# A change to a kernel

A Trainium2 kernel in raw Bass. Each change is traced through the code before it is run; then its result is given, and at the end why.

## The inputs

The reference program's inputs, by name, type and shape:

~~~text
L0_attn_x: float32 [4, 1024, 256]
L0_attn_W_theta: float32 [64, 256]
L0_attn_W_phi: float32 [64, 256]
L0_attn_W_g: float32 [256, 256]
L0_ffn_ln1_w: float32 [256]
L0_ffn_ln2_w: float32 [256]
L0_ffn_wqkv: float32 [384, 256]
L0_ffn_wo: float32 [256, 256]
L0_ffn_gate_w: float32 [8, 256]
L0_ffn_w13: float32 [8, 1024, 256]
L0_ffn_w2: float32 [8, 256, 512]
~~~

## The kernel

This version passes the check below. Parts that the changes do not touch are left out, as marked.

~~~python
import itertools
from collections import deque
from contextlib import ExitStack
import numpy as np
import concourse.bass as bass
from concourse import mybir
F32 = mybir.dt.float32
BF16 = mybir.dt.bfloat16
I32 = mybir.dt.int32
U32 = mybir.dt.uint32
ALU = mybir.AluOpType
ACT = mybir.ActivationFunctionType
AX = mybir.AxisListType
P = 128
NBATCH, SEQ, D = 4, 1024, 256
KD = D // P
TPB = SEQ // P
NTILE = NBATCH * TPB
LATENT = 64
NH, NKV, HD = 16, 4, 16
GRP = NH // NKV
QK = (NH + NKV) * HD
QKV = (NH + 2 * NKV) * HD
NE, TOPK, FFN = 8, 2, 512
KF = FFN // P
EPS = 1e-5
CH = 512
QR = SEQ // CH
TPR = CH // P
THETA = 10000.0
HK = NKV * HD // 2
KPARTS = (3, 2, 1)
STACK = sum(KPARTS) * HD
NMAX = 2
NPACK = 1 + GRP
MASKED = -1e38
NSTACK = 3
GROUPS = ((0,), (1,), (2,), (3,))
RW = D + 2
NOWHERE = 1 << 20
PAD_BLOCKS = 4
NBLK, NYOUT, NLABEL = 4, 3, 8
NSLOT, NGATED = 4, 4
LAST = len(GROUPS) - 1
HB = P // 2
def split_rows():
    blocks, left = [], [0]
    for gi, g in enumerate(GROUPS):
        n = left[-1] + TOPK * len(g) * SEQ
        blocks.append(-(-((n + NE * (HB - 1)) // HB) // 2) if gi == LAST else -(-(n - NE * (P - 1)) // P))
        left.append(n - blocks[-1] * P)
    return blocks, left[:-1]
NB, LEFT = split_rows()
NLEFT = max(LEFT) // P
assert all(n in (0, NLEFT * P) for n in LEFT)
MOST = 16
assert all(LEFT[gi] + len(g) * SEQ <= MOST * P for gi, g in enumerate(GROUPS))
STAGED = sum(NB[:2])
HALVES = (LEFT[LAST] + TOPK * len(GROUPS[LAST]) * SEQ + NE * (HB - 1)) // HB
SURE = -(-(LEFT[LAST] + TOPK * len(GROUPS[LAST]) * SEQ - NE * HB) // P)
NMIXED = NB[LAST] - SURE
NHALF = 2 * NMIXED
EARLIEST = sum(NB[:LAST]) - NMIXED + 2
WORK = [(gi, c) for gi in range(LAST) for c in range(NB[gi])] + [(LAST, c) for c in range(SURE)]
for i in range(NMIXED):
    WORK.insert(EARLIEST + 2 * i, (LAST, SURE + i))
MIXED_BLOCKS = range(EARLIEST, EARLIEST + 2 * NMIXED, 2)
HEAD_GROUPS = [(b, g) for b in range(NBATCH) for g in range(NKV)]
def max_units(r):
    if r:
        return [(jj, hh, 1, CH, (jj + 1) * P) for jj in range(TPR) for hh in range(GRP)]
    units = []
    for jj in range(TPR):
        w = (jj + 1) * P
        nh = GRP if jj < 2 else 2
        units += [(jj, h0, nh, w if jj < 2 else CH, w) for h0 in range(0, GRP, nh)]
    return units
def max_banks(r, u):
    return 1 if not r and max_units(r)[u][0] == 0 else 2
def heads_in(r, kt):
    n = min(GRP, CH // (CH - max(kt * P - r * CH, 0)))
    return n, range(0, GRP, n)
KEYS = ((0, 1, 2, 3), (4, 0, 5, 1, 6, 2, 7, 3))
ROOMY = (NBATCH - 1) * NKV * sum(map(len, KEYS))
def probs_of(m):
    return m % 3 if m < ROOMY else m % 2
def probs_before(m):
    return [n for n in range(max(m - 3, 0), m) if probs_of(n) == probs_of(m)][-1:]
def all_scored(b, g, r, kt):
    return ("score", b, g, r, kt, heads_in(r, kt)[1][-1])
RSQRT_STEPS = 11
NORM1_STEPS, NORM2_STEPS, NORM3_STEPS = RSQRT_STEPS + 2, RSQRT_STEPS + 5, RSQRT_STEPS + 1
HALF = TPB // 2
def gram_steps(b):
    return KD if b else TPB
PROJECT_DUE = ((-900, -800), (-2, 24), (8, 36), (20, 48))
def route_steps(gi):
    return 14, 3 + 1 + 3 + 2 * (gi > 0) + 4 + (12 if gi == LAST else 13) + 6 + 14 * (gi > 0), 3 + 7 * (gi == LAST)
def scatter_steps(gi):
    return new_rows(gi) + [("scatter", gi, TOPK, c) for c in range(NLEFT * (gi > 0))]
def new_rows(gi):
    return [("scatter", gi, s, c) for s in range(TOPK) for c in range(len(GROUPS[gi]) * TPB)]
LATENCY, COLD, FIRST_ROWS = 0.05, 0.1, 4.0
TURN, LIKE = 0.1, (2.0, 0.1)
DRAIN = {"PE": 0.15, "DVE": 0.08, "ACT": 0.11, "POOL": 0.04, "SP": 0.1}
LANDING = {"load_x": 7.0, "x1_store": 5.0, "x1_load": 6.0, "split_store": 3.2, "stack": 3.5, "maxT": 2.0, "pack": 3.0, "recip_store": 3.5, "spread": 8.0, "base_store": 4.0,
           "fill": 6.0, "carry": 7.0, "w13": 8.0, "w2": 8.0, "scatter": 4.5, "fetch": 5.0, "down": 3.5}
WORK_OF = {
    "weights": (("SP", 8.5),), "pair": (("PE", 1.9), ("ACT", 0.5)), "prepare": (("DVE", 2.0),),
    "load_x": (("SP", 1.0),), "stats": (("DVE", 0.33),), "aggr": (("DVE", 0.07),), "norm1": (("DVE", 0.08),), "xn": (("ACT", 0.49),),
    "xnT": (("PE", 0.44), ("ACT", 0.49)), "square": (("PE", 1.8), ("ACT", 0.49)), "x1": (("PE", 1.77), ("DVE", 0.61)),
    "stats2": (("DVE", 0.34),), "aggr2": (("DVE", 0.07),), "norm2": (("DVE", 0.08),), "h": (("ACT", 0.49),), "hT": (("PE", 0.44), ("ACT", 0.49)),
    "v": (("PE", 1.9), ("ACT", 0.55)), "gate_wo": (("PE", 0.5), ("ACT", 0.2)), "gate_h": (("DVE", 0.13),), "k_mm": (("PE", 1.75), ("DVE", 2.03)), "q1_mm": (("PE", 1.75),), "q2_mm": (("PE", 1.75), ("DVE", 2.4)),
    "split_store": (("SP", 0.6),), "stack": (("SP", 1.25),), "maxT": (("PE", 0.15), ("DVE", 0.52), ("SP", 1.2)),
    "mask": (("POOL", 0.6),), "pack": (("SP", 3.1),), "recip": (("DVE", 0.46),), "recip_store": (("SP", 0.6),), "spread": (("SP", 2.5),),
    "norm": (("POOL", 2.3),), "xhat": (("ACT", 0.49),), "wo": (("PE", 0.9), ("DVE", 0.35)), "square_sum": (("ACT", 0.41),), "base": (("POOL", 0.62),), "base_store": (("SP", 0.6),), "x1_store": (("SP", 1.2),), "x1_load": (("SP", 1.2),),
    "norm3": (("DVE", 0.08),), "h2": (("ACT", 0.4),), "fold": (("ACT", 1.04),),
    "gate": (("DVE", 0.13),), "route": (("DVE", 0.11),), "rank": (("PE", 0.2), ("DVE", 0.3)), "weight": (("DVE", 0.1),),
    "wexp": (("ACT", 0.11),), "scatter": (("POOL", 1.3),), "carry": (("SP", 0.6),), "ids": (("POOL", 0.4),), "fill": (("SP", 0.6),), "w13": (("SP", 0.6),), "w2": (("SP", 0.6),),
    "fetch": (("SP", 0.6),), "label": (("POOL", 0.2),), "blockT": (("PE", 0.23), ("DVE", 0.4)), "gatedT": (("PE", 0.44), ("ACT", 0.49)), "stage_even": (("ACT", 0.97),), "stage_odd": (("DVE", 0.68),), "down_even": (("ACT", 0.97),), "down_odd": (("DVE", 0.68),),
    "down": (("PE", 1.73), ("DVE", 0.4), ("POOL", 1.6))}
def work_of(step):
    stage, *at = step
    if stage == "gram":
        took = ("PE", 0.865 * TPB / gram_steps(at[0]))
        return (took, ("ACT", 0.49)) if at[1] == gram_steps(at[0]) - 1 else (took,)
    if stage == "split":
        b, c, u, i = at
        return ((("DVE", 0.6) if not b else ("POOL", 1.22), ("ACT", 0.53), ("POOL", 1.13), ("ACT", 0.53), ("DVE", 0.6) if not b else ("POOL", 1.13))[i],)
    if stage == "max":
        b, g, r, u = at
        jj, h0, nh, pitch, w = max_units(r)[u]
        columns = CH + w if r else nh * w
        return ("PE", (columns + P * nh * (not r)) / 2400 + 0.01), ("DVE", (0.17 if r else 0.07) + columns / 960)
    if stage in ("score", "pv"):
        b, g, r, kt = at[:4]
        w = CH - max(kt * P - r * CH, 0)
        if stage == "score":
            n = heads_in(r, kt)[0]
            return ("PE", n * w / 2400 + 0.01), ("ACT", 0.06 + n * w / 1200)
        last = kt == KEYS[r][-1]
        return (("PE", 0.03 + w / 600), ("ACT", 0.49)) if last else (("PE", 0.03 + w / 600),)
    if stage == "up":
        took = 1.72 if at[0] < STAGED else 1.87 if mixed(at[0]) else 1.82
        return (("PE", took), ("DVE", 0.6)) if at[1] else (("PE", took), ("ACT", 0.49), ("DVE", 0.6))
    if stage == "down" and mixed(at[0]):
        return ("PE", 1.85), ("DVE", 0.4), ("POOL", 1.6 if adds(at[0] + 1) - adds(at[0]) == 1 else 5.1)
    return WORK_OF[stage]
def mixed(w):
    return w in MIXED_BLOCKS
def mixed_before(w):
    return sum(v < w for v in MIXED_BLOCKS)
COPIES = [(w, i) for w in range(STAGED, len(WORK)) for i in range(2 if mixed(w) else 1)]
def copies_of(w):
    return [n for n, (v, _) in enumerate(COPIES) if v == w]
def adds(n):
    return n + mixed_before(n) - (mixed_before(n) == NMIXED and HALVES % 2)
ENGINES = ("PE", "DVE", "ACT", "POOL", "SP")
RING = 7
IN_RING = ("pair", "xnT", "gram", "square", "x1", "hT", "v", "k_mm", "q1_mm", "q2_mm", "max", "maxT", "score", "wo", "gate_wo", "rank",
           "blockT", "up", "gatedT", "down")
WARM, WINDOW, WARM_TOOK, WARM_FROM = 0.8, 3.4, 0.22, 5.0
SPACING = 3.5
AHEAD = {"DVE": 1.7, "ACT": 1.9}
def plan():
    orders, steps, place = {e: [] for e in ENGINES}, [], {}
# ... lines 167 to 172 left out
    NEVER = 1e9
    worked = deque()
    def chunk(b, g, r):
        return (b * NKV + g) * QR + r
    def chunk_at(m):
        return m // QR // NKV, m // QR % NKV, m % QR
    pvs = [("pv", b, g, r, kt) for b, g in HEAD_GROUPS for r in range(QR) for kt in KEYS[r]]
    pv_at = {step: m for m, step in enumerate(pvs)}
    def through(b, g):
        return [all_scored(b, g, QR - 1, last_kt[-1]), ("max", b, g, QR - 1, len(max_units(QR - 1)) - 1)]
    def gated_free(w):
        if w < STAGED:
            return [("gatedT", w - 2)] if w > 1 else [pvs[ROOMY - 1]]
        return [("down", w - NGATED)] if w - NGATED >= STAGED else [("gatedT", STAGED - 2)]
    def in_order(step):
        stage, b, i = step
        first = HALF // 2 if stage == "hT" else HALF
        return [(stage, b, i - 1)] if i == first else []
# ... lines 191 to 237 left out
        if stage in ("k_mm", "q1_mm", "q2_mm"):
# ... lines 239 to 307 left out
        if stage in ("rank", "wexp"):
# ... lines 309 to 341 left out
        if stage in ("stage_even", "stage_odd"):
# ... lines 343 to 345 left out
        if stage in ("down_even", "down_odd"):
# ... lines 347 to 352 left out
    FILLS = [("fill", i) for i in range(-(-NB[LAST] // PAD_BLOCKS))]
    def spread_over(first, last, steps):
        for i, step in enumerate(steps):
            yield first + (last - first) * i / max(len(steps) - 1, 1), step
    KTS = sum((r + 1) * TPR for r in range(QR))
    WHOLE = NKV * KTS
# ... lines 359 to 364 left out
        steps += [(2, ("gram", b, i)) for i in range(gram_steps(b))] + [(2, ("square", b, i)) for i in range(2)]
# ... lines 366 to 374 left out
    def close(b):
        steps = [("gate_h", b)] + [("xhat", b, j) for j in range(TPB)]
        for j in range(TPB):
            steps += [("wo", b, j), ("square_sum", b, j)]
        steps += [("norm3", b, i) for i in range(NORM3_STEPS)]
        return steps + [("gate", b)] + [("h2", b, j) for j in range(TPB)]
    def route(gi):
        hot = route_steps(gi)[0]
        return [("route", gi, i) for i in range(hot)] + [("wexp", gi), ("rank", gi)] + [("route", gi, i) for i in range(hot, sum(route_steps(gi)))]
    def sent(gi):
        steps = []
        for step in scatter_steps(gi):
            steps += [("weight", gi, step[2])] * (step[3] == 0 and step[2] < TOPK) + [step]
        return steps
    def scores():
        for n, (b, g) in enumerate(HEAD_GROUPS):
            at = n * KTS
            for r in range(QR):
                for kt in KEYS[r]:
                    for hh in heads_in(r, kt)[1]:
                        yield at, ("score", b, g, r, kt, hh)
                    at += 1
    def masks():
        for b, g in HEAD_GROUPS:
            for r in range(QR):
                for kt in [kt for kt in KEYS[r] if kt >= r * TPR]:
                    yield pv_at["pv", b, g, r, kt], ("mask", b, g, r, kt)
    def maxima():
        for n, (b, g) in enumerate(HEAD_GROUPS):
            steps = [s for r in range(QR) for s in [("max", b, g, r, u) for u in range(len(max_units(r)))] + [("maxT", b, g, r)]]
            first = len(max_units(0)) + 1 if n == 0 else 0
            yield from spread_over(-KTS, -KTS + 2, steps[:first])
            yield from spread_over((n - 1) * KTS + KTS * (n == 0), (n - 1) * KTS + 10, steps[first:])
    def stacks():
        for n, (b, g) in enumerate(HEAD_GROUPS):
            yield from spread_over((n - 1) * KTS - 6, (n - 1) * KTS, [("stack", b, g, c, qp) for c in range(QR) for qp in range(len(KPARTS))])
    def experts():
        n, steps = len(WORK), [("blockT", 0)]
        for w in range(n + 1):
            steps += [("up", w, 0)] * (w < n) + [("gatedT", w - 1)] * (0 < w <= STAGED or mixed(w - 1)) + [("blockT", w + 1)] * (w + 1 < n)
            steps += [("up", w, 1)] * (w < n) + [("down", w - 1)] * (w > 0)
        return [(LATER + i, s) for i, s in enumerate(steps)]
    LATER = 1e5
    END = NBATCH * WHOLE
# ... lines 419 to 431 left out
    for stage in ("recip", "recip_store", "spread", "norm"):
        streams.append((iter([((b * KD + k + 1) * 2 * KTS + 3, (stage, b, k)) for b in range(NBATCH) for k in range(KD)]), False))
    for gi, g in enumerate(GROUPS):
        at = (g[-1] + 1) * WHOLE
        streams += [(spread_over(at + 12, at + 60, route(gi)), False), (iter([(LATER + 100 * (gi == LAST) if step[0] == "scatter" else at + 30, step) for step in sent(gi)]), False)]
    for b in range(NBATCH):
# ... lines 438 to 442 left out
        for i in range(5):
            streams.append((spread_over(last - 8, last + 4, [("split", b, c, u, i) for c in range(QR) for u in range(3)]), False))
        streams.append((spread_over(last - 6, last + 6, [("split_store", b, c, u) for c in range(QR) for u in range(3)]), False))
        at = (b + 1) * WHOLE
        streams.append((spread_over(at, at + 12, close(b)), False))
        streams.append((spread_over(at, at + 8, [("base", b, j) for j in range(TPB)]), False))
    per_batch = {"load_x": 1, "x1_store": 1, "x1_load": 1, "stats": TPB, "aggr": TPB, "norm1": 2 * NORM1_STEPS, "xn": TPB, "xnT": TPB // 2, "gram": 0, "square": 2, "x1": TPB // 2,
                 "stats2": TPB, "aggr2": TPB, "norm2": 2 * NORM2_STEPS, "h": TPB, "hT": TPB // 2, "v": 2, "k_mm": QR, "q1_mm": QR, "q2_mm": QR,
                 "split": 15 * QR, "split_store": 3 * QR, "xhat": TPB, "wo": TPB, "base": TPB, "square_sum": TPB, "norm3": NORM3_STEPS, "h2": TPB,
                 "gate": 1, "gate_h": 1}
    streams, lazy = [s for s, _ in streams], [late for _, late in streams]
    def seat(step):
        n = max_banks(*step[3:]) if step[0] == "max" else KD if step[:2] == ("gram", 0) else 1
        at = min(range(RING - n + 1), key=lambda i: max(empty[i:i + n]))
        return at, n
    def ready_at(step):
        ready = 0.0
        for s in needs(step):
            if s not in done:
                return None
            ready = max(ready, done[s] + LATENCY)
        return ready
    def keep_warm(until):
        while True:
            at = clock["PE"]
            while worked and worked[0][1] < until - WINDOW:
                worked.popleft()
# ... lines 470 to 472 left out
            free = [i for i in range(RING) if empty[i] + LATENCY <= at]
            if not free:
                return
            step = ("warm", count.get("warm", 0))
            count["warm"] = step[1] + 1
            orders["PE"].append(step)
            steps.append(step)
            place[step] = free[0], 1
            clock["PE"] = at + WARM_TOOK
            worked.append((at, clock["PE"]))
    heads = [next(s, None) for s in streams]
    known = [None] * len(streams)
    progress, now, sent_at, quartered = -1000.0, 0.0, 0.0, False
    while any(heads) or any(q for e in ENGINES for q in pending[e].values()):
        best = None
        picks = {}
        for engine in ENGINES:
# ... lines 490 to 506 left out
                if step[0] == "gram" and count.get("gram", 0) < sum(gram_steps(b) for b in range(step[1])) or (
                        len(step) > 1 and count.get(step[0], 0) < per_batch.get(step[0], 0) * step[1]):
# ... lines 509 to 530 left out
        for engine, pick in picks.items():
            if best is None or pick[1] < best[1][1]:
                best = engine, pick
        engine, (_, start, n, due, step, i) = best
        chain = work_of(step)
# ... lines 536 to 545 left out
        orders[engine].append(step)
        in_ring = step[0] in IN_RING
        if i == 0:
            steps.append(step)
            count[step[0]] = count.get(step[0], 0) + 1
            heads[n], known[n] = next(streams[n], None), None
            if in_ring and not (step[0] == "gram" and step[2]):
                place[step] = seat(step)
                for k in range(place[step][0], sum(place[step])):
# ... lines 555 to 557 left out
        else:
            pending[engine][step[0]].pop(0)
            backlog[engine] -= chain[i][1]
        if i + 1 < len(chain):
            following = chain[i + 1][0]
            queue = pending[following].setdefault(step[0], [])
            queue.append((end + DRAIN[engine] + LATENCY, min(due, 0.0) if due >= LATER else due, step, i + 1))
            if step[0] == "up":
                queue.sort(key=lambda part: part[2])
            backlog[following] += chain[i + 1][1]
        else:
            done[step] = end + DRAIN[engine] + (FIRST_ROWS if step == ("load_x", 0) else LANDING.get(step[0], 0.0))
        if in_ring and engine in ("DVE", "ACT") and all(e not in ("DVE", "ACT") for e, _ in chain[i + 1:]):
            for s in [("gram", step[1], 0)] if step[0] == "gram" else [step, ("q1_mm", *step[1:])] if step[0] == "q2_mm" else [step]:
                for k in range(place[s][0], sum(place[s])):
                    empty[k] = end + DRAIN[engine]
    assert not any(heads)
    return orders, steps, place
class Queue:
    def __init__(self, engine, sem):
        self.engine, self.sem, self.passed = engine, sem, {}
    def wait_ge(self, name, n):
        if n > self.passed.get(name, 0):
            self.passed[name] = n
            self.engine.wait_ge(self.sem[name], n)
def slot(name, depth, m, parts=1):
    return f"{name}{m % depth}", 16 * parts * (m // depth + 1)
def mega_kernel(nc, x, wtheta, wphi, wgT, ln1, ln2, wqkvT, wo, woT, gateT, w13T, w2T,
                rope_q, rope_k, eye, tri, ids, out):
    with ExitStack() as ctx:
        orders, steps, place = plan()
        nth, last = {}, {}
        for step in steps:
            last[step[0]] = nth[step] = last.get(step[0], 0) + 1
        def sb(name, shape, dt=F32):
            return ctx.enter_context(nc.sbuf_tensor(name, shape, dt))[:]
        def carve(mem, sizes):
            at, views = 0, []
            for n in sizes:
                views.append(mem[:, at:at + n])
                at += n
            assert at <= mem.shape[1], (at, mem.shape)
            return views
        def grid(view, a):
            return view.rearrange("p (a b) -> p a b", a=a)
# ... lines 603 to 606 left out
        xn, xnT = [grid(v, TPB) for v in sets[0:2]], [grid(v, KD) for v in sets[2:4]]
        h, hT = xn, xnT
        gram, gw, mix = grid(gram_f, KD), grid(gw_f, KD), grid(mix_f, KD)
# ... lines 610 to 640 left out
        ident = sb("ident", [P, P])
# ... lines 642 to 644 left out
        before = sb("before", [P, P], BF16)
# ... lines 646 to 676 left out
        def gated_of(w):
            return gated[w % 2] if w < STAGED else (gated + gatedT)[w % NGATED]
# ... lines 679 to 693 left out
        def masked(w):
            n = (CH + w) // 2
            return bass.AP(masking.tensor, masking.offset + CH - (n - P) - P, [masking.ap[0], [P, 2], [1, n]])
        def hot(gi):
            return routing[gi][4].bitcast(BF16)[:, 0:len(GROUPS[gi]) * TPB * NE]
        def places(gi):
            nt = len(GROUPS[gi]) * TPB
            wk, wts = routing[gi][6], routing[gi][5]
            return (wk[:, 0:nt], wk[:, nt:2 * nt], routing[gi][9][:, 0:NLEFT]), (wts[:, 0:nt], wts[:, nt:2 * nt])
        psum = ctx.enter_context(nc.psum_tensor("psum", [P, 8 * CH], F32))[:]
        bank = [psum[:, i * CH:(i + 1) * CH] for i in range(8)]
        pv_bank = bank[7]
        assert all(len(g) == 1 for g in GROUPS)
        emptied = {
            "pair": lambda s: ("pair_out", 1), "xnT": lambda s: ("xnT_out", nth[s]), "gram": lambda s: ("gram_out", s[1] + 1),
            "square": lambda s: ("square_out", nth[s]), "x1": lambda s: ("x1", nth[s]), "hT": lambda s: ("hT_out", nth[s]),
            "v": lambda s: ("v_out", 2 * nth[s]), "k_mm": lambda s: ("rope", 7 * nth[s] - 4), "q1_mm": lambda s: ("rope", 7 * nth[s]),
            "q2_mm": lambda s: ("rope", 7 * nth[s]), "max": lambda s: ("max", nth[s]), "maxT": lambda s: ("neg", 2 * nth[s]),
            "score": lambda s: ("exp", nth[s]), "wo": lambda s: ("x2", nth[s]), "gate_wo": lambda s: ("gate_wo", KD),
            "rank": lambda s: ("rank_out", 2 * nth[s]), "blockT": lambda s: ("blockT_out", nth[s]),
            "up": lambda s: ("gated", nth[s]), "gatedT": lambda s: ("gatedT_out", nth[s]), "down": lambda s: ("y", nth[s])}
        turn, free = {}, {}
        for step in steps:
            if step in place:
                at, n = place[step]
                turn[step] = psum[:, at * CH:(at + n) * CH], [free[i] for i in range(at, at + n) if i in free]
                if step[0] != "warm":
                    for i in range(at, at + n):
                        free[i] = emptied[step[0]](step)
        def gram_parts(b):
            return grid(turn["gram", b, 0][0], KD)[:, :, 0:D]
        recips = nc.dram_tensor("recips", [NBATCH * KD, 2 * QR, GRP, CH], F32, kind="Internal").ap()
        parts = [nc.dram_tensor(f"qk_parts{b}", [3, QR, QK, CH], BF16, kind="Internal").ap() for b in range(NBATCH)]
        rows = [nc.dram_tensor(f"routed{i}", [n * P + (LEFT + [0])[i + 1], RW], F32, kind="Internal").ap() for i, n in enumerate(NB)]
# ... lines 728 to 731 left out
        def kview(w):
            return w.rearrange("(k p) n -> p k n", p=P)
        def q_rows(b, qp, c):
            return parts[b][qp, c, 0:NH * HD, :].rearrange("(i g h) t -> g i (h t)", g=NKV, h=GRP)
# ... lines 736 to 747 left out
        sem = {n: ctx.enter_context(nc.semaphore(n)) for n in names}
        def buffer_loaded(q, b, g, r):
            n = b * NKV + g
            for c in range(r + 1):
                q.wait_ge(f"stack{n % NSTACK}_{c}", 16 * 2 * len(KPARTS) * (n // NSTACK + 1))
        def stack_read(q, b, g):
            q.wait_ge("score_mm", nth[all_scored(b, g, QR - 1, KEYS[-1][-1])])
            q.wait_ge("max_mm", nth["max", b, g, QR - 1, len(max_units(QR - 1)) - 1])
        def attention_done(q):
            q.wait_ge("pv_mm", last["pv"])
            stack_read(q, *HEAD_GROUPS[-1])
        def landed(q, name, depth, n):
            for m in range(max(n - depth, 0), n):
                q.wait_ge(*slot(name, depth, m))
        def split_unit(b, c, u):
            return (b * QR + c) * 3 + u
        def chunk(b, g, r):
            return (b * NKV + g) * QR + r
        def scatters(gi):
            return sum(len(scatter_steps(i)) for i in range(gi + 1))
        def rows_sent(gi):
            return scatters(gi - 1) + len(new_rows(gi))
        def routed(gi, part):
            n = sum(sum(route_steps(i)) for i in range(gi))
            first, second, third = route_steps(gi)
            return n + {"hot": first, "places": first + second, "all": first + second + third}[part]
        block = ctx.enter_context(nc.Block())
        @block.sync
        def _(e):
            q = Queue(e, sem)
            def load_x(b):
                for i in range(2):
                    half = slice(i * TPB // 2, (i + 1) * TPB // 2)
                    q.wait_ge(f"x_half{i}", 16 * b)
                    if b > 1:
                        q.wait_ge("x1_store", 32 * (b - 1))
                        q.wait_ge("h", TPB * (b - 1))
                    e.dma_start(x1[b % 2][:, half], x_v[b][:, half]).then_inc(sem[f"x_half{i}"], 16)
            load_x(0)
            e.dma_start(ident, eye).then_inc(sem["load_eye"], 16)
            e.dma_start(wt_f, wtheta).then_inc(sem["load_latent"], 16)
            e.dma_start(wp_f, wphi).then_inc(sem["load_latent"], 16)
# ... lines 790 to 800 left out
            def projected():
                q.wait_ge("square_mm", last["square"])
                q.wait_ge("v_mm", last["v"])
                q.wait_ge("q2_mm", last["q2_mm"])
                q.wait_ge("split_lo", last["k_mm"] * 3)
                q.wait_ge("rope", 7 * last["k_mm"])
                landed(q, "split_store", 4, last["k_mm"] * 3)
                q.wait_ge("x1_store", 32 * NBATCH)
            for step in orders["SP"]:
# ... lines 810 to 833 left out
                elif stage == "stack":
# ... lines 835 to 838 left out
                    if n >= NSTACK:
                        stack_read(q, *HEAD_GROUPS[n - NSTACK])
                    e.dma_start(s[to:to + nk * HD, c, GRP, :], parts[b][0:nk, c, NH * HD + g:QK:NKV, :].rearrange("s i t -> i s t")).then_inc(landing, 16)
                    e.dma_start(s[to:to + nk * HD, c, 0:GRP, :].rearrange("p h t -> p (h t)"),
                                q_rows(b, qp, c)[g].unsqueeze(1).broadcast_to([HD, nk, GRP * CH])).then_inc(landing, 16)
# ... lines 844 to 888 left out
                elif stage == "fill":
# ... lines 890 to 893 left out
                    q.wait_ge("set", 2)
                    e.dma_start(to, pad.unsqueeze(1).broadcast_to([P, to.shape[1], RW])).then_inc(sem[f"pad_store{m % 2}"], 16)
                elif stage == "carry":
                    gi, = at
# ... lines 898 to 928 left out
            def setting():
                nonlocal made
                q.wait_ge("set", made)
                made += 1
# ... lines 933 to 1045 left out
        def _(e):
            q = Queue(e, sem)
            for step in orders["ACT"]:
                stage, *at = step
                if stage == "pair":
                    q.wait_ge("pair_mm", 1)
                    e.activation(pairT, grid(turn[step][0], KD), ACT.Copy, scale=float(D) ** -0.5).then_inc(sem["pair_out"], 1)
                elif stage == "xn":
                    b, j = at
# ... lines 1055 to 1058 left out
                    o = b % 2
                    e.activation(xn[o][:, j], x1[o][:, j], ACT.Identity, bias=rt[:, o, 4, j:j + 1], scale=rt[:, o, 0, j:j + 1]).then_inc(sem["xn"], 1)
                elif stage == "h":
                    b, j = at
                    o = b % 2
                    q.wait_ge("norm2", NORM2_STEPS * (2 * b + j // HALF + 1))
                    q.wait_ge("gram_mm", nth["gram", b, gram_steps(b) - 1])
                    q.wait_ge("xnT_mm", TPB // 2 * (b + 1))
                    e.activation(h[o][:, j], x1[o][:, j], ACT.Identity, bias=shifts[:, b, 1, j:j + 1], scale=scales[:, b, 1, j:j + 1]).then_inc(sem["h"], 1)
# ... lines 1068 to 1075 left out
                elif stage == "h2":
# ... lines 1077 to 1079 left out
                    q.wait_ge("base", nth[step])
                    e.activation(hr, hr, ACT.Copy, scale=rstd2[:, j:j + 1]).then_inc(sem["h2"], 1)
                elif stage == "fold":
                    k, ex = at
                    w = w13_s[:, k, ex * 2 * FFN:(ex + 1) * 2 * FFN]
                    q.wait_ge(*slot("w13_load", 4, nth[step] - 1))
                    q.wait_ge("load_ln2", 16)
                    e.activation(w, w, ACT.Copy, scale=ln2_s[:, k:k + 1]).then_inc(sem["w13"], 1)
                elif stage == "square_sum":
                    b, j = at
                    q.wait_ge("x2", nth[step])
                    q.wait_ge("norm3", NORM3_STEPS * (b - 1) + 1)
                    e.activation(attnT.bitcast(BF16)[:, 0, j * D:(j + 1) * D], hrow[:, j, 0:D], ACT.Square, accum_out=sumsq[:, j:j + 1]).then_inc(sem["square_sum"], 1)
                elif stage == "xnT":
                    b, c = at
                    q.wait_ge("xnT_mm", nth[step])
                    if b > 1:
                        q.wait_ge("v_mm", 2 * (b - 1))
                        q.wait_ge("q2_mm", QR * (b - 1))
                    e.activation(xnT[b % 2][:, :, 2 * c * P:(2 * c + 2) * P], grid(turn[step][0], KD), ACT.Copy).then_inc(sem["xnT_out"], 1)
                elif stage == "gram" and at[1] == gram_steps(at[0]) - 1:
                    q.wait_ge("gram_mm", nth[step])
                    e.activation(gram, gram_parts(at[0]), ACT.Copy).then_inc(sem["gram_out"], 1)
                elif stage == "square":
                    q.wait_ge("square_mm", nth[step])
                    e.activation((gw, mix)[at[1]], grid(turn[step][0], KD), ACT.Copy).then_inc(sem["square_out"], 1)
                elif stage == "hT":
                    b, c = at
                    q.wait_ge("hT_mm", nth[step])
                    q.wait_ge("x1_mm", TPB // 2 * (b + 1))
                    e.activation(hT[b % 2][:, :, 2 * c * P:(2 * c + 2) * P], grid(turn[step][0], KD), ACT.Copy).then_inc(sem["hT_out"], 1)
                elif stage == "v":
                    b, c = at
                    tiles = slice(c * HALF, (c + 1) * HALF)
                    got = turn[step][0][:, 0:HALF * (NKV * HD + NE)].rearrange("p (t c) -> p t c", t=HALF)
                    q.wait_ge("v_mm", nth[step])
                    q.wait_ge("set", 3)
                    e.activation(v1[:, b, tiles, :, 0:HD], got[:, :, 0:NKV * HD].rearrange("p t (g c) -> p t g c", g=NKV), ACT.Copy).then_inc(sem["v_out"], 1)
                    e.activation(early[:, b, tiles], got[:, :, NKV * HD:], ACT.Copy).then_inc(sem["v_out"], 1)
                elif stage == "gate_wo":
                    q.wait_ge("gate_wo_mm", 1)
                    q.wait_ge("load_wo", 32)
                    for k in range(KD):
                        e.activation(wo_s[:, k, 0:NE], turn[step][0][:, k * NE:(k + 1) * NE], ACT.Copy).then_inc(sem["gate_wo"], 1)
                elif stage == "split" and at[3] in (1, 3):
                    b, c, u, i = at
                    m, n = split_unit(b, c, u), (2 * HK, P, P)[u]
                    if i == 1:
                        q.wait_ge("split_sum", m + 1)
                        q.wait_ge(*slot("split_store", 4, m - 2))
                        e.activation(splits[m % 2][0:n, 0], qk32[m % 2][0:n], ACT.Copy).then_inc(sem["split_hi"], 1)
                    else:
                        q.wait_ge("split_res", m + 1)
                        e.activation(splits[m % 2][0:n, 1], qres[m % 2][0:n], ACT.Copy).then_inc(sem["split_mid"], 1)
                elif stage == "score":
                    b, g, r, kt, hh = at
# ... lines 1136 to 1140 left out
                elif stage == "pv":
                    b, g, r, kt = at
                    if kt == KEYS[r][-1]:
                        m = chunk(b, g, r)
                        q.wait_ge("pv_mm", nth[step])
                        q.wait_ge(*slot("pack", 2, m - 2, NPACK))
                        e.activation(heads_out[m % 2], pv_bank, ACT.Copy).then_inc(sem["pv_out"], 1)
                elif stage == "wexp":
                    gi, = at
# ... lines 1150 to 1163 left out
                elif stage == "gatedT":
# ... lines 1165 to 1169 left out
                    q.wait_ge("pv_mm", ROOMY)
                    e.activation(gatedT[w % 2] if w < STAGED else mixedT[mixed_before(w) % 2], turn[step][0], ACT.Copy).then_inc(sem["gatedT_out"], 1)
                elif stage == "stage_even":
                    n, = at
                    w, i = COPIES[n]
                    gi, c = WORK[w]
                    q.wait_ge("w13", KD * NE)
                    q.wait_ge("route", routed(gi, "all"))
                    attention_done(q)
                    if n >= NSLOT:
                        q.wait_ge("up_mm", 2 * (COPIES[n - NSLOT][0] + 1))
                    of = bexp_half[0:1, 2 * mixed_before(w) + i:2 * mixed_before(w) + i + 1] if mixed(w) else bexp[gi][0:1, c:c + 1]
                    at_w = e.value_load(of, min_val=0, max_val=(NE - 1) * 2 * FFN)
                    e.activation(slots[n % NSLOT][:, 0], w13_s[:, 0, bass.ds(at_w, 2 * FFN)], ACT.Copy).then_inc(sem["stage_even"], 1)
                elif stage == "down_even":
                    w, = at
                    q.wait_ge("route", routed(LAST, "all"))
                    attention_done(q)
                    q.wait_ge("square_sum", NTILE)
# ... lines 1189 to 1191 left out
                    at_w = e.value_load(bexp_half[0:1, 2 * mixed_before(w) + 0:2 * mixed_before(w) + 1], min_val=0, max_val=(NE - 1) * 2 * FFN)
                    e.activation(w2_slots[2 * (mixed_before(w) % 2) + 0], w2_mem[:, bass.ds(at_w, KF * D)], ACT.Copy).then_inc(sem["down_even"], 1)
        @block.vector
        def _(e):
            q = Queue(e, sem)
            made = {}
            def in_chain(name):
                q.wait_ge(name, made.get(name, 0))
                made[name] = made.get(name, 0) + 1
# ... lines 1201 to 1218 left out
            def norm1(b):
                q.wait_ge("xn", TPB * (b - 1))
                for half in range(2):
                    s, m = (v[:, b % 2][:, :, half * HALF:(half + 1) * HALF] for v in (rt, mv.rearrange("p s t c -> p s c t")))
                    q.wait_ge("aggr", TPB * b + HALF * (half + 1))
                    in_chain("norm1")
                    e.tensor_scalar(s[:, 1], m[:, 1], EPS, None, ALU.add).then_inc(sem["norm1"], 1)
                    yield
                    yield from rsqrt("norm1", s[:, 0], s[:, 1], s[:, 2], s[:, 3])
                    in_chain("norm1")
                    e.scalar_tensor_tensor(s[:, 4], m[:, 0], -1.0, s[:, 0], ALU.mult, ALU.mult).then_inc(sem["norm1"], 1)
                    yield
            def norm2(b):
                q.wait_ge("xn", TPB * (b + 1))
                for half in range(2):
                    s, m, scale, shift = (v[:, :, half * HALF:(half + 1) * HALF] for v in (
# ... lines 1235 to 1253 left out
            def norm3(b):
                q.wait_ge("square_sum", TPB * (b + 1))
                q.wait_ge("h2", TPB * b)
                t = rt[:, 2]
                in_chain("norm3")
                e.tensor_scalar(t[:, 1], sumsq, 1.0 / D, EPS, ALU.mult, ALU.add).then_inc(sem["norm3"], 1)
                yield
                yield from rsqrt("norm3", rstd2, t[:, 1], t[:, 2], t[:, 3])
# ... lines 1262 to 1274 left out
                def by_expert(v):
                    return v.unsqueeze(1).broadcast_to([P, nt, NE])
                def by_row(v):
                    return v.unsqueeze(2).broadcast_to([P, nt, NE])
# ... lines 1279 to 1439 left out
                    def of_left(v):
                        return v.unsqueeze(1).broadcast_to([P, NLEFT, NE])
# ... lines 1442 to 1524 left out
            def go_on(make, *key):
                if (make, key) not in chains:
                    chains[make, key] = make(*key)
                next(chains[make, key])
            for step in orders["DVE"]:
                stage, *at = step
                if stage == "prepare":
                    q.wait_ge("load_eye", 16)
                    e.tensor_copy(identb, ident).then_inc(sem["const"], 1)
                    q.wait_ge("load_tri", 16)
                    e.tensor_scalar(causal, tri_in[:, 0:P], MASKED, None, ALU.mult).then_inc(sem["const"], 1)
# ... lines 1536 to 1558 left out
                elif stage == "x1":
                    b, i = at
                    to = x1[b % 2][:, 2 * i:2 * i + 2]
                    q.wait_ge("x1_mm", nth[step])
                    q.wait_ge("xn", TPB * (b + 1))
                    e.tensor_tensor(to, grid(turn[step][0], 2), to, ALU.add).then_inc(sem["x1"], 1)
                elif stage == "stats2":
                    b, j = at
# ... lines 1567 to 1569 left out
                elif stage == "aggr2":
                    b, j = at
                    q.wait_ge("stats2", nth["stats2", b, j])
                    q.wait_ge("xn", TPB * (b + 1))
                    e.bn_aggr(mv[:, b % 2, j], st[:, b % 2, j]).then_inc(sem["aggr2"], 1)
                elif stage == "norm2":
# ... lines 1576 to 1610 left out
                elif stage == "max":
# ... lines 1612 to 1618 left out
                    if r:
                        q.wait_ge("const", 6)
                        keys = grid(turn[step][0][:, 0:CH + w], 2)
                        e.tensor_tensor_reduce(keys, keys, masked(w), 1.0, -3e38, ALU.add, ALU.max, to).then_inc(sem["max"], 1)
                    else:
                        e.tensor_reduce(to, took, AX.X, ALU.max).then_inc(sem["max"], 1)
                elif stage == "maxT":
                    b, g, r = at
# ... lines 1627 to 1701 left out
                elif stage == "stage_odd":
# ... lines 1703 to 1705 left out
                    q.wait_ge("w13", KD * NE)
                    q.wait_ge("route", routed(gi, "all"))
                    attention_done(q)
                    if n >= NSLOT:
# ... lines 1710 to 1713 left out
                elif stage == "down_odd":
                    w, = at
                    q.wait_ge("route", routed(LAST, "all"))
                    attention_done(q)
                    q.wait_ge("square_sum", NTILE)
# ... lines 1719 to 1724 left out
        def _(e):
            q = Queue(e, sem)
            offset = {}
            for step in orders["PE"]:
# ... lines 1729 to 1733 left out
                if stage == "warm":
                    q.wait_ge("load_eye", 16)
                    e.matmul(bk[:, 0:P], ident, ident, start=True, stop=True)
                elif stage == "pair":
                    q.wait_ge("load_latent", 32)
                    for k in range(KD):
                        m = e.matmul(bk[:, k * D:(k + 1) * D], wp_f[:, k * P:(k + 1) * P], wt_f, start=True, stop=True)
                    m.then_inc(sem["pair_mm"], 1)
                elif stage == "xnT":
                    b, c = at
                    q.wait_ge("load_eye", 16)
                    q.wait_ge("xn", nth["xn", b, 2 * c + 1])
                    for i in range(4):
                        j, k = 2 * c + i % 2, i // 2
                        m = e.transpose(bk[:, i * P:(i + 1) * P], xn[b % 2][:, j, k * P:(k + 1) * P], ident)
                    m.then_inc(sem["xnT_mm"], 1)
                elif stage == "gram":
                    b, i = at
                    to = gram_parts(b)
                    q.wait_ge("xn", TPB * (b + 1) if b else i + 1)
                    for j, k in [(j, i) for j in range(TPB)] if b else [(i, k) for k in range(KD)]:
                        m = e.matmul(to[:, k], xn[b % 2][:, j, k * P:(k + 1) * P], xn[b % 2][:, j], start=(j == 0), stop=(j == TPB - 1))
                    m.then_inc(sem["gram_mm"], 1)
                elif stage == "square":
                    b, second = at
                    lhs, rhs = (pairT, gw) if second else (gram, wgT_s)
                    if second:
                        q.wait_ge("square_out", nth[step] - 1)
                        q.wait_ge("pair_out", 1)
                    else:
                        q.wait_ge("gram_out", b + 1)
                        q.wait_ge("load_wg", 16)
                    for r in range(KD):
                        for k in range(KD):
                            m = e.matmul(bk[:, r * D:(r + 1) * D], lhs[:, k, r * P:(r + 1) * P], rhs[:, k], start=(k == 0), stop=(k == KD - 1))
                    m.then_inc(sem["square_mm"], 1)
                elif stage == "x1":
                    b, i = at
                    q.wait_ge("square_out", KD * (b + 1))
                    q.wait_ge("xnT_out", TPB // 2 * (b + 1))
                    for c in range(2):
                        j = 2 * i + c
                        for k in range(KD):
                            m = e.matmul(bk[:, c * D:(c + 1) * D], xnT[b % 2][:, k, j * P:(j + 1) * P], mix[:, k], start=(k == 0), stop=(k == KD - 1))
                    m.then_inc(sem["x1_mm"], 1)
                elif stage == "hT":
                    b, c = at
                    q.wait_ge("h", nth["h", b, 2 * c + 1])
                    for i in range(4):
                        j, k = 2 * c + i % 2, i // 2
                        m = e.transpose(bk[:, i * P:(i + 1) * P], h[b % 2][:, j, k * P:(k + 1) * P], ident)
                    m.then_inc(sem["hT_mm"], 1)
                elif stage == "v":
# ... lines 1787 to 1832 left out
                elif stage == "maxT":
                    b, g, r = at
                    q.wait_ge("max", nth["max", b, g, r, len(max_units(r)) - 1])
                    e.transpose(bk[0:16, 0:P], mx[:, r], ident).then_inc(sem["maxT_mm"], 1)
                elif stage == "score":
                    b, g, r, kt, hh = at
# ... lines 1839 to 1878 left out
                elif stage == "up":
# ... lines 1880 to 1882 left out
                    if half == 0:
                        q.wait_ge("route", routed(gi, "all"))
                        q.wait_ge("w13", KD * NE)
                    if half == 0 and not mixed(w):
# ... lines 1887 to 1911 left out
                elif stage == "down":
                    w, = at
                    q.wait_ge(*(("gated", 2 * (w + 1)) if w >= STAGED and not mixed(w) else ("gatedT_out", nth["gatedT", w])))
                    rowsT = gatedT[w % 2] if w < STAGED else mixedT[mixed_before(w) % 2] if mixed(w) else gated_of(w)
                    for i in range(4):
# ... lines 1917 to 1927 left out
def rope_tables():
    inv_freq = (np.float32(1.0) / np.power(np.float32(THETA), np.arange(0, HD, 2, dtype=np.float32) / np.float32(HD))).astype(np.float32)
    freqs = (np.arange(SEQ, dtype=np.float32)[:, None] * inv_freq[None, :]).T
    cos, sin = np.cos(freqs), np.sin(freqs)
    q = np.stack([np.repeat(a, NH, axis=0) for a in (cos, sin)])
    k = np.stack([np.repeat(np.concatenate(a), NKV, axis=0) for a in ((cos, cos), (-sin, sin))])
    return np.ascontiguousarray(q), np.ascontiguousarray(k)
def kernel(L0_attn_x, L0_attn_W_theta, L0_attn_W_phi, L0_attn_W_g, L0_ffn_ln1_w, L0_ffn_ln2_w,
# ... lines 1936 to 1938 left out
    def lay(a):
        return np.ascontiguousarray(np.asarray(a))
# ... lines 1941 to 1955 left out
    args = [nc.dram_tensor(k, v.shape, mybir.dt.from_np(v.dtype), kind="ExternalInput").ap() for k, v in ins.items()]
    out = nc.dram_tensor("out_0", [NBATCH, SEQ, D], F32, kind="ExternalOutput").ap()
# ... lines 1958 to 1961 left out
~~~

## The check

Each version is built for the chip and then run in the instruction-level simulator with its race detector on. The run must end, and the outputs must be finite and agree with the reference within bounds. A version can fail by a data race, a semaphore race, a deadlock, NaN or inf, wrong values, a read of memory that it has not written, or a refusal by the build. The simulator fills memory that was never written with NaN and refuses most reads of bytes that still belong to an earlier tile. The race detector takes semaphore waits and drains, with what follows from them, as order. Queue order serves between TensorE's matmuls and transposes, except in the row-tile case below; on another engine it does not order a compute instruction's write after an earlier compute instruction's read, whatever the distance. It also counts as data races, when nothing orders them, two engines on one PSUM bank and 32-partition quadrant, reads included; two matmuls from different row tiles of one tiling mode into one bank and quadrant; and two Pool instructions in which different Q7 cores both read or both write the same 16 partitions, the cores being counted from each operand's start partition. A wait on an engine's compute instruction covers its earlier compute instructions. Most reads of SBUF or PSUM bytes last written under another tensor's name are refused, padding included.

## Change 1, to the kernel above

~~~diff
--- before.py
+++ after.py
@@ -122,8 +122,9 @@
 def work_of(step):
     stage, *at = step
     if stage == "gram":
-        took = ("PE", 0.865 * TPB / gram_steps(at[0]))
-        return (took, ("ACT", 0.49)) if at[1] == gram_steps(at[0]) - 1 else (took,)
+        if at[0]:
+            return ("PE", 1.85 if at[1] else 3.46), ("ACT", 0.29)
+        return (("PE", 0.865), ("ACT", 0.49)) if at[1] == TPB - 1 else (("PE", 0.865),)
     if stage == "split":
         b, c, u, i = at
         return ((("DVE", 0.6) if not b else ("POOL", 1.22), ("ACT", 0.53), ("POOL", 1.13), ("ACT", 0.53), ("DVE", 0.6) if not b else ("POOL", 1.13))[i],)
@@ -567,7 +568,7 @@
             backlog[following] += chain[i + 1][1]
         else:
             done[step] = end + DRAIN[engine] + (FIRST_ROWS if step == ("load_x", 0) else LANDING.get(step[0], 0.0))
-        if in_ring and engine in ("DVE", "ACT") and all(e not in ("DVE", "ACT") for e, _ in chain[i + 1:]):
+        if in_ring and not (step[0] == "gram" and not step[2]) and engine in ("DVE", "ACT") and all(e not in ("DVE", "ACT") for e, _ in chain[i + 1:]):
             for s in [("gram", step[1], 0)] if step[0] == "gram" else [step, ("q1_mm", *step[1:])] if step[0] == "q2_mm" else [step]:
                 for k in range(place[s][0], sum(place[s])):
                     empty[k] = end + DRAIN[engine]
@@ -705,7 +706,7 @@
         pv_bank = bank[7]
         assert all(len(g) == 1 for g in GROUPS)
         emptied = {
-            "pair": lambda s: ("pair_out", 1), "xnT": lambda s: ("xnT_out", nth[s]), "gram": lambda s: ("gram_out", s[1] + 1),
+            "pair": lambda s: ("pair_out", 1), "xnT": lambda s: ("xnT_out", nth[s]), "gram": lambda s: ("gram_out", 2 * s[1] + 1),
             "square": lambda s: ("square_out", nth[s]), "x1": lambda s: ("x1", nth[s]), "hT": lambda s: ("hT_out", nth[s]),
             "v": lambda s: ("v_out", 2 * nth[s]), "k_mm": lambda s: ("rope", 7 * nth[s] - 4), "q1_mm": lambda s: ("rope", 7 * nth[s]),
             "q2_mm": lambda s: ("rope", 7 * nth[s]), "max": lambda s: ("max", nth[s]), "maxT": lambda s: ("neg", 2 * nth[s]),
@@ -1097,9 +1098,13 @@
                         q.wait_ge("v_mm", 2 * (b - 1))
                         q.wait_ge("q2_mm", QR * (b - 1))
                     e.activation(xnT[b % 2][:, :, 2 * c * P:(2 * c + 2) * P], grid(turn[step][0], KD), ACT.Copy).then_inc(sem["xnT_out"], 1)
-                elif stage == "gram" and at[1] == gram_steps(at[0]) - 1:
+                elif stage == "gram":
+                    b, i = at
                     q.wait_ge("gram_mm", nth[step])
-                    e.activation(gram, gram_parts(at[0]), ACT.Copy).then_inc(sem["gram_out"], 1)
+                    if b:
+                        e.activation(gram[:, i], gram_parts(b)[:, i], ACT.Copy).then_inc(sem["gram_out"], 1)
+                    else:
+                        e.activation(gram, gram_parts(b), ACT.Copy).then_inc(sem["gram_out"], 1)
                 elif stage == "square":
                     q.wait_ge("square_mm", nth[step])
                     e.activation((gw, mix)[at[1]], grid(turn[step][0], KD), ACT.Copy).then_inc(sem["square_out"], 1)
@@ -1752,7 +1757,11 @@
                     to = gram_parts(b)
                     q.wait_ge("xn", TPB * (b + 1) if b else i + 1)
                     for j, k in [(j, i) for j in range(TPB)] if b else [(i, k) for k in range(KD)]:
-                        m = e.matmul(to[:, k], xn[b % 2][:, j, k * P:(k + 1) * P], xn[b % 2][:, j], start=(j == 0), stop=(j == TPB - 1))
+                        own = i * P if b else 0
+                        m = e.matmul(to[:, k, own:], xn[b % 2][:, j, k * P:(k + 1) * P], xn[b % 2][:, j, own:], start=(j == 0), stop=(j == TPB - 1))
+                    if b and i:
+                        q.wait_ge("gram_out", 2 * b)
+                        m = e.transpose(to[:, 1, 0:P], gram[:, 0, P:], ident)
                     m.then_inc(sem["gram_mm"], 1)
                 elif stage == "square":
                     b, second = at
@@ -1761,7 +1770,7 @@
                         q.wait_ge("square_out", nth[step] - 1)
                         q.wait_ge("pair_out", 1)
                     else:
-                        q.wait_ge("gram_out", b + 1)
+                        q.wait_ge("gram_out", 2 * b + 1)
                         q.wait_ge("load_wg", 16)
                     for r in range(KD):
                         for k in range(KD):
~~~

### Trace

1. The hunks in order.
- `work_of`: for b > 0 each gram step is a PE part (3.46 for i=0, 1.85 for i=1) followed by an ACT part of 0.29. Batch 0 keeps its figures, written out.
- Planner `empty`: a gram step with `step[2]` zero does not free its ring bank.
- `emptied["gram"]`: the count goes from b+1 to 2b+1.
- ACT gram: for b > 0 each step copies its own part `[:, i]`, so `gram_out` rises by 2 per batch.
- PE gram: for b > 0 and i=1 only columns 128..255 are multiplied; then comes a wait on `gram_out` 2b and a transpose of `gram[:, 0, P:]` into `to[:, 1, 0:P]`.
- PE square: the first half waits on `gram_out` 2b+1.

2. Counts. Batch 0 makes one increment, at i=7, so `gram_out`=1, and square(0) waits 1. Batch 1: the copy of part 0 makes 2 and the copy of part 1 makes 3; the transpose waits 2 and square waits 3. Batch 3: 6 and 7; waits 6 and 7. `emptied` gives 1, 3, 5, 7, which are the last copies. `gram_mm` still rises once per step, so every `nth["gram", ...]` stays right, the `h` wait included. These agree.

3. Which ACT steps exist? For batch 0, `work_of` adds an ACT part only at `at[1] == TPB - 1`, so ACT meets only ("gram", 0, 7) and copies both parts. For b > 0, `gram_steps` is KD=2, so i is 0 or 1 and both appear. The unguarded `elif stage == "gram"` therefore handles exactly these.

4. Values. With i=0, `own`=0: eight matmuls fill rows 0..127 of G, 256 columns. With i=1, `own`=128: the stationary operand is xn columns 128..255 and the moving one the same, giving G[128:256, 128:256] in `to[:, 1, 128:256]`. G is xn.T @ xn, symmetric. `gram[:, 0, P:]` holds G[0:128, 128:256]; its transpose is G[128:256, 0:128], which belongs in `to[:, 1, 0:P]`. The copy after it takes all 256 columns of part 1. The figures are right.

5. Accumulation bits. Does i=1's start harm part 0? As the Trainium skill's PSUM page states, a first matmul clears bits over the whole 2 KiB bank but not data. Part 0's group has finished by then, so its data survives. The transpose's own start clears bits after the j=7 matmul has finished its group, and nothing accumulates afterwards. This closes on both counts.

6. Operands of the transpose: a [128,128] SBUF block and `ident`, which is F32. The declaration of `gram_f` is left out; `gram` already feeds matmuls. The output is 128 fp32 columns in one bank. The RAW on `gram[:, 0]` is covered by `q.wait_ge("gram_out", 2 * b)` just before it.

7. Overwriting `gram`: ACT now writes `gram[:, 0]` after ("gram", b, 0). The readers are square(b-1, 0) on PE and the new transpose of batch b-1. The ACT wait on `gram_mm` covers PE work issued earlier, which includes the old transpose. Whether square(b-1) precedes gram(b, 0) on PE lies in left-out needs; if the project dues are a batch apart, nothing printed contradicts it. The copy of part 1 touches a different half from the one the transpose reads, and waits for the transpose's `gram_mm` anyway.

8. Banks. `seat` gives `KD if step[:2] == ("gram", 0) else 1`, so for b > 0 the pair of steps has one bank, seated only at i=0. `gram_parts(b)` is `grid(turn["gram", b, 0][0], KD)[:, :, 0:D]`: 512 fp32 columns split as 2 × 256. Part 0 is columns 0..255 and part 1 is columns 256..511 of the same 2 KiB bank, on all 128 partitions. Batch 0 has two banks but a single copy at the end.

9. Who touches that bank between ("gram", b, 0) and ("gram", b, 1)? Take b=1. After PE's i=0 increment (`gram_mm`=9), ACT waits 9 and reads part 0 with `e.activation(gram[:, i], gram_parts(b)[:, i], ...)`. PE's i=1 step waits on `xn` 16, already passed by i=0, and issues matmuls j=0..7 to columns 384..511 of that bank. Only after all eight comes `q.wait_ge("gram_out", 2)`. So the gram step itself puts nothing between the ACT read and eight PE writes to the same bank and all four quadrants. Disjoint columns do not help: the PSUM page counts a collision by bank and quadrant. Before the change, ACT read only after the last gram step, so this pair did not exist.

10. Could another wait order it? An earlier PE wait on any ACT semaphore raised after the part 0 copy would do, such as `exp` for a pv or for reuse of a ring bank. That needs other PE steps to fall between the two gram steps, late enough to wait on a signal behind the copy, in each of batches 1, 2 and 3. The two steps are neighbours in the project stream. The planner may hold i=1 until the copy's modelled end if a left-out need names ("gram", b, 0), but modelled time is not a semaphore. The deciding needs are left out (project too), so an accidental cover remains possible but is promised by no printed line.

11. Deadlock: PE at i=1 waits for the ACT copy of part 0. If ACT's order placed that copy behind work needing later PE steps, it would hang. With a need on gram i=0 it cannot; that need is not printed. The copy is short and its input ready early, so this is less likely than step 9.

12. Reuse of the bank: the planner's `empty` for i=0 is left until i=1's ACT part, and the real wait is on 2b+1, after the last copy. This closes.

13. Weighing: values, counts and bits hold. The finding is the ACT read of part 0 against the i=1 matmuls in one bank, with the new wait placed after those matmuls. It is met first in batch 1 and recurs in 2 and 3; all three would have to be covered by chance. The forecast is a PSUM bank conflict reported as a data race.

Verdict before the run: it fails with a data race (chance of passing: 27 in 100).

### Result

The version failed with a data race.

~~~text
PsumBankConflict: PSUM bank conflict (core 0): Activation READ(psum) and the earlier PE WRITE(psum) both use PSUM bank 4, partitions 0-31, and nothing orders them: the earlier instruction is PE instruction #162 and engine Activation is only synchronized with PE instructions through #152.
Prior Instruction I-10460 :  PE Matmult out=[dt.float32@psum_set+2432:[[4096, 128], [1, 128]]] in=[dt.float32@w13_mem_set+3456:[[16384, 128], [1, 128]], dt.float32@w13_mem_set+3456:[[16384, 128], [1, 128]]] start_tensor_calc=False stop_tensor_calc=False tile_size=(128, 128) tile_position=(0, 0) 
Current Instruction I-2903 : ACT Activation wait:S[gram_mm]>=9 out=[dt.float32@w13_mem_set+8192:[[16384, 128], [1, 256]]] in=[dt.float32@psum_set+2048:[[4096, 128], [1, 256]], 0, 1, 0] func=ActivationFunctionType.Copy  update:S[gram_out]++1
~~~

## Trying a fix

Step 9 found it. ACT's `gram_mm` >= 9 is batch 1's part 0 copy, from column 2048; PE #162 writes columns 2432..2559, part 1's upper half, both in bank 4. PE must wait on `gram_out` 2b before its eight matmuls; the transpose stays covered.

~~~diff
--- before.py
+++ after.py
@@ -1757,9 +1757,10 @@
                     to = gram_parts(b)
                     q.wait_ge("xn", TPB * (b + 1) if b else i + 1)
+                    if b and i:
+                        q.wait_ge("gram_out", 2 * b)
                     for j, k in [(j, i) for j in range(TPB)] if b else [(i, k) for k in range(KD)]:
                         own = i * P if b else 0
                         m = e.matmul(to[:, k, own:], xn[b % 2][:, j, k * P:(k + 1) * P], xn[b % 2][:, j, own:], start=(j == 0), stop=(j == TPB - 1))
                     if b and i:
-                        q.wait_ge("gram_out", 2 * b)
                         m = e.transpose(to[:, 1, 0:P], gram[:, 0, P:], ident)
                     m.then_inc(sem["gram_mm"], 1)
~~~

The part 0 copy raises `gram_out` to 2, 4 and 6 in batches 1 to 3, so every i=1 write follows that read. No count or bank changes. The wait only moves within one PE step, so it adds no circular wait that was not there already. What remains is whatever the first fault hid: the ACT order behind left-out needs, or a later overwrite of `gram`. Both look less likely than a pass. Chance of passing: 85 in 100.

The patched version passed the check.

The run confirms that the moved wait orders the part 0 copy before the i=1 writes in batches 1 to 3, and no further fault appeared; the patched version was not run on a chip. It cures the fault, giving up the overlap of that copy with those matmuls. "PE must wait" is too strong: `seat` could instead give each later batch two banks, one per part.

## Why change 1 failed

The rule is in the check and in the Trainium skill's PSUM page: two engines with nothing to order them on one bank and quadrant can collide even at disjoint columns. The old kernel also held both parts of a later batch in one bank, but its one ACT copy ran after the last gram step, behind `gram_mm`. By that page a chip would be harmed when the accesses overlap: `PSUM_COLLISION`, status 1004, wrong data read. Not run on a chip.

The trace in hindsight. Step 9 decided it, and the message bears it out.

Step 7's order of square(b-1) before gram(b, 0) rested on left-out lines, and its "a batch apart" was a guess. Step 10's accidental cover and step 11's hang were left open for the same reason. The first result settles step 10 for batch 1: nothing ordered the pair.

The patched version, which only moves the wait within the i=1 step, shows no race, no hang and no wrong outputs in the simulator, so steps 7 and 11 close there. Steps 2 to 5 on counts, values and bits fit that pass.

To carry over. When one evacuation of a PSUM bank is split so that the first part may be read before TensorE has finished the second, check that the parts lie in different banks or quadrants or, if they share a bank and quadrant, that the first evacuation is ordered, by its own wait or through another, before the second part's first matmul rather than only before the data's later use.
